# A change to a kernel

A Trainium2 kernel in raw Bass. Each change is traced through the code before it is run; then its result is given, and at the end why.

## The inputs

From the reference program:

~~~python
kernel_name = 'mk_conv_preact_d2_conv_nhwc128_4fff38'
~~~

The reference program's inputs, by name, type and shape:

~~~text
x: float32 [2, 128, 128, 128]
L0_conv_norm1_w: float32 [1]
L0_conv_norm1_b: float32 [1]
L0_conv_kqv_wr: float32 [3, 1, 8, 16, 8]
L0_conv_kqv_wi: float32 [3, 1, 8, 16, 8]
L0_conv_kqv_bias: float32 [3, 8]
L0_conv_kqv_sw: float32 [3, 8, 1]
L0_conv_kqv_sb: float32 [3, 8]
L0_conv_p_wr: float32 [8, 1, 32, 16]
L0_conv_p_wi: float32 [8, 1, 32, 16]
L0_conv_p_bias: float32 [1]
L0_conv_p_sw: float32 [1, 8]
L0_conv_p_sb: float32 [1]
L0_conv_attn_norm_w: float32 [1]
L0_conv_attn_norm_b: float32 [1]
L0_conv_norm2_w: float32 [4]
L0_conv_norm2_b: float32 [4]
L0_conv_mix_wr: float32 [2, 4, 4, 32, 16]
L0_conv_mix_wi: float32 [2, 4, 4, 32, 16]
L0_conv_mix_bias: float32 [2, 4]
L0_conv_mix_sw: float32 [2, 4, 4]
L0_conv_mix_sb: float32 [2, 4]
L0_conv_mon_w: float32 [4]
L0_conv_mon_b: float32 [4]
L1_conv_Wa1: float32 [128, 16]
L1_conv_ba1: float32 [16]
L1_conv_Wa2: float32 [128, 16]
L1_conv_ba2: float32 [16]
L1_conv_Wb1: float32 [128, 16]
L1_conv_bb1: float32 [16]
L1_conv_Wb2: float32 [128, 16]
L1_conv_bb2: float32 [16]
L1_conv_ln2_g: float32 [16]
L1_conv_ln2_b: float32 [16]
L1_conv_Wg: float32 [128, 128]
L1_conv_bg: float32 [128]
L1_conv_Wz: float32 [16, 128]
L1_conv_bz: float32 [128]
~~~

## The kernel

This version passes the check below. Parts that the changes do not touch are left out, as marked.

~~~python
from contextlib import ExitStack
import numpy as np
import concourse.bass as bass
from concourse import mybir
F32 = mybir.dt.float32
ALU = mybir.AluOpType
ACT = mybir.ActivationFunctionType
AX = mybir.AxisListType
BATCH = 2
N = 128
HW = N * N
HEADS = 8
KX, KY = 32, 16
CH = 8
TILE = 512
TILES = HW // TILE
C = 16
EPS = 1e-5
L0, L1 = 8.0, float(np.sqrt(128.0))
DC = L0 * L0
KX_ORDER = np.concatenate([np.arange(0, 16), -np.arange(1, 17)])
CONST_PARTS = [("fh", 128), ("fw", 128), ("inv1", 1024), ("inv2", 512), ("f2w", 32), ("f2h", 512),
               ("swap", 128), ("varw", 256), ("ident", 128), ("ones", 128), ("quad", 128), ("rho", 1), ("pair", 2)]
COL_PARTS = [("n2w", 1), ("n2b", 1), ("monw", 1), ("monb", 1), ("lng", 1),
             ("lnb", 1), ("kq", 256), ("mix", 512), ("mixrev", 64), ("skip", 256),
             ("wz", 256), ("wg", 128), ("wab", 256), ("bab", 2)]
VEC_PARTS = [("sw", 24), ("sb", 24), ("bias", 24), ("psw", 8), ("n1w", 1), ("n1b", 1), ("pbias", 1),
             ("psb", 1), ("anw", 1), ("anb", 1), ("pdc", 8), ("mixsb", 256), ("bg", 128), ("bz", 256)]
def spans(parts):
    at, out = 0, {}
    for name, n in parts:
        out[name] = slice(at, at + n)
        at += n
    return out, at
CONST, CONST_N = spans(CONST_PARTS)
COL, COL_N = spans(COL_PARTS)
VEC, VEC_N = spans(VEC_PARTS)
def inverse_rows(za, c):
    return za[:, :].rearrange("p (h r k) -> p k r h", r=2, k=KY)[:, 2 * c:2 * c + 2]
LEAD = 16
def features(za, u):
    return za[:, TILE * u:TILE * u + TILE].rearrange("p (j s b) -> p s j b", j=2, s=4)
class Units:
    def __init__(self, parts):
        self.at, self.n = {}, 0
        for name, n in parts:
            self.at[name] = self.n
            self.n += n
        assert self.n % 4 == 0, self.n
    def __call__(self, name, k=0):
        return self.at[name] + k
AU = Units([("st1", 32), ("st2", 8), ("xft", 4), ("xct", 2), ("pt", 2), ("inv0", 8), ("y", 32),
            ("inv1", 8), ("p1", 48), ("zh", 4), ("inv2", 8), ("p2", 32),
            ("x2t", 32), ("abx", 8), ("af", 4), ("lead", LEAD), ("znt", 4), ("zz", 32)])
VU = Units([("s1t", 1), ("sum", 2), ("sbc", 1), ("xft", 4), ("gram", 1), ("sc", 2), ("u", 2), ("fy", 2), ("inv0", 8),
            ("rows", 2), ("o0", 2), ("var0", 1), ("inv1", 8), ("h1t", 32), ("zh", 4), ("hc", 2), ("o1", 2), ("var1", 1),
            ("inv2", 8), ("gn2", 1), ("bias", 2), ("ab", 16), ("z", 4), ("gate", TILES - LEAD)])
def first_pass():
    order = []
    for g in range(TILES + 4):
        if g < TILES:
            order.append(("tile", g))
        if g >= 5 and g % 4 == 1:
            order.append(("fw", (g - 5) // 4))
        if g >= 7 and g % 4 == 3:
            order.append(("zf", (g - 7) // 4))
    return order
FIRST_PASS = first_pass()
def p1_unit(kind, k):
    return AU("p1", FIRST_PASS.index((kind, k)))
def added_by_dve(g):
    return (g + 1) // 3
def aby_unit(k):
    return VU("ab", k + max(0, k - 2))
def abt_unit(k):
    return VU("ab", min(k + 2, 7) + k + 1)
def tile_rows(image, g):
    at = 2048 * (g // 4)
    return image[:, at:at + 2048].rearrange("p (e q n) -> p e q n", e=2, q=4)[:, :, g % 4, :]
class Signal:
    def __init__(self, nc, ctx, name, per):
        self.sem, self.per = ctx.enter_context(nc.semaphore(name)), per
    def at(self, b, n):
        return b * self.per + n
    def full(self, b, unit):
        return b * self.per + unit + 1
    def free(self, b, unit):
        return b * self.per + unit + 1
    def emptied(self, b, unit):
        return b * self.per + unit + 5
def bc(ap, axis, n):
    v = ap.unsqueeze(axis)
    shape = list(v.shape)
    shape[axis] = n
    return v.to_broadcast(shape)
DVE_STEPS = 99
POOL_STEPS = 8
def build(nc, x, const, cols, vec, proj, kernels_dram, out):
    ctx = ExitStack()
    with ctx:
        def sb(name, n, parts=N):
            return ctx.enter_context(nc.sbuf_tensor(name, [parts, n], F32))
        def sig(name, per):
            return Signal(nc, ctx, name, per)
        big1, big2 = sb("big1", HW), sb("big2", HW)
        za, zb = sb("za", 4096), sb("zb", 4096)
        cst, col, vc = sb("cst", CONST_N), sb("col", COL_N), sb("vc", VEC_N)
        def K(name):
            return cst[:, CONST[name]]
        def W(name):
            return col[:, COL[name]]
        def B(name):
            return vc[:, VEC[name]]
        ident, ones = K("ident"), K("ones")
        inv1, f2h = K("inv1"), K("f2h")
        yw = big2[:, 0:8320].rearrange("p (a t) -> p a t", t=N)
        xh = [z_[:, at:at + 1024].rearrange("p (t w) -> p t w", w=N) for z_ in (za, zb) for at in (2048, 3072)]
        s2p = za[:, 0:2048].rearrange("p (j w) -> p j w", w=N)
        def part(n, size=1024):
            return big2[:, 1024 * n:1024 * n + size]
        xcg, xc, xs = part(0), part(1), part(2)
# ... lines 122 to 125 left out
        sc, prob, pt = part(8), part(9), part(10)
        wh = [part(11), part(12), part(4), part(5)]
        ul, fy = part(13), part(14)
# ... lines 129 to 140 left out
        xr = [za[:, 0:2048], za[:, 2048:4096]]
        h1w = sb("h1w", 4 * TILE)
        fwr = sb("fwr", 2 * TILE)
        sq = [h1w[:, 0:1024], h1w[:, 1024:2048]]
        imag = [zb[:, 1024 * i:1024 * i + 1024] for i in range(1, 4)] + [h1w[:, 0:1024]]
        s12, mr_bc, root = sb("s12", 256), sb("mr_bc", 256), sb("root", 128)
        fws, gram, sbc, tq, tu = (sb(n, m) for n, m in (("fws", 128), ("gram", 128), ("sbc", 128), ("tq", 128), ("tu", 128)))
        at_, bt, dmat, m1s = (sb(n, 128) for n in ("at", "bt", "dmat", "m1s"))
        diag, crow = sb("diag", 384), sb("crow", 128)
        gs, sm = sb("gs", 128), sb("sm", 64)
        bn = sb("bn", TILES * 6)
        wabs, wgs, wzs, bgs = sb("wabs", 256), sb("wgs", 128), sb("wzs", 256), sb("bgs", 128)
        mrt, mit, ccol, wsum = sb("mrt", 32), sb("mit", 32), sb("ccol", 8), sb("wsum", 8)
        pj, crt = big2[0:HEADS, 12288:14466], fwr[0:HEADS, 0:1024]
        tmp8, vr8 = big2[0:HEADS, 14848:15360], big2[0:HEADS, 15360:15872]
        banks_a = [ctx.enter_context(nc.psum_tensor(f"bank_a{i}", [N, TILE], F32)) for i in range(4)]
        banks_v = [ctx.enter_context(nc.psum_tensor(f"bank_v{i}", [N, TILE], F32)) for i in range(4)]
        def A(n):
            return banks_a[n % 4]
        def V(n):
            return banks_v[n % 4]
        loaded = sig("loaded", 0)
        set_lnb, set_pe, set_crt, set_step = (sig(n, 0) for n in ("set_lnb", "set_pe", "set_crt", "set_step"))
        tables_stored = sig("tables_stored", 0)
        act_full, act_done = sig("act_full", AU.n), sig("act_done", AU.n)
        vec_full, vec_done = sig("vec_full", VU.n), sig("vec_done", VU.n)
        dve_step, pool_step = sig("dve_step", DVE_STEPS), sig("pool_step", POOL_STEPS)
        root_ask, root_got = sig("root_ask", 7), sig("root_got", 9)
        x_in = [sig(f"x_in{j}", 16) for j in range(8)]
        xh_in = [sig(f"xh_in{s}", 64) for s in range(4)]
        squared, square_used = sig("squared", 16), sig("square_used", 16)
        sums_ready, gn_ready, fw_ready, diag_ready = (sig(n, 1) for n in ("sums_ready", "gn_ready", "fw_ready", "diag_ready"))
        gx_ready = sig("gx_ready", 8)
        xf_ready, xc_ready, low_ready = (sig(n, 1) for n in ("xf_ready", "xc_ready", "low_ready"))
        rh_t2, rh_ready, rh_used = sig("rh_t2", 8), sig("rh_ready", 8), sig("rh_used", 6)
# ... lines 176 to 185 left out
        def _(sync):
            def load_rows(b, k):
                sync.dma_start(big1[:, 2048 * k:2048 * k + 2048],
                               x[b, :, 16 * k:16 * k + 16].rearrange("t h w -> t (h w)")).then_inc(x_in[k].sem, 16)
            def load_tokens(b, j):
                sync.dma_start(xh[j % 4], x[b, 8 * j:8 * j + 8].rearrange("t h w -> h t w")).then_inc(xh_in[j % 4].sem, 16)
            sync.dma_start(cst[:, :], const).then_inc(loaded.sem, 16)
            sync.dma_start(col[:, :], cols).then_inc(loaded.sem, 16)
            sync.dma_start(vc[:, :], vec.to_broadcast([N, VEC_N])).then_inc(loaded.sem, 16)
            sync.dma_start(pj, proj).then_inc(loaded.sem, 16)
            for b in range(BATCH):
                for j in range(16):
                    if j >= 4:
                        sync.wait_ge(act_done.sem, act_done.emptied(b, AU("st1", 2 * j - 7)))
                    if j >= 4 or b == 0:
                        load_tokens(b, j)
                    if b == 0 and j % 2 == 1:
                        load_rows(b, j // 2)
                if b == 0:
                    sync.wait_ge(set_crt.sem, 1)
                    sync.dma_start(kernels_dram, crt).then_inc(tables_stored.sem, 16)
                    sync.wait_ge(tables_stored.sem, 16)
                for h in range(HEADS):
                    if h >= 4:
                        sync.wait_ge(wh_ready.sem, wh_ready.at(b, h - 3))
                        sync.wait_ge(wh_t2.sem, wh_t2.at(b, h - 3))
                    elif h == 0:
                        sync.wait_ge(xc_ready.sem, xc_ready.at(b, 1))
                    sync.dma_start(cri[h % 4], kernels_dram[h:h + 1, :].to_broadcast([N, 1024]))\
                        .then_inc(cri_in[h % 4].sem, 16)
                for j in range(8):
                    if j < 2:
                        sync.wait_ge(vec_full.sem, vec_full.full(b, VU("inv2", 7)))
                    else:
                        sync.wait_ge(x2_half.sem, x2_half.at(b, 4 * (j - 1)))
                    sync.dma_start(xr[j % 2], x[b, :, 16 * j:16 * j + 16].rearrange("t h w -> t (h w)"))\
                        .then_inc(xr_in[j % 2].sem, 16)
                if b + 1 < BATCH:
                    for k in range(4):
                        if k == 0:
                            sync.wait_ge(vec_done.sem, vec_done.emptied(b, VU("z", 3)))
                        elif k == 2:
                            sync.wait_ge(act_done.sem, act_done.emptied(b, AU("znt", 3)))
                        load_tokens(b + 1, k)
                for j in range(8):
                    sync.wait_ge(out_ready.sem, out_ready.at(b, 4 * (j + 1)))
                    sync.dma_start(out[b, :, 16 * j:16 * j + 16].rearrange("t h w -> t (h w)"),
                                   big2[:, 2048 * j:2048 * j + 2048]).then_inc(stored.sem if j < 5 else stored_high.sem, 16)
                    if b + 1 < BATCH:
                        load_rows(b + 1, j)
            sync.wait_ge(stored.sem, stored.at(BATCH, 16))
            sync.wait_ge(stored_high.sem, stored_high.at(BATCH, 16))
        @block.tensor
        def _(pe):
            mm, tr = nc.tensor.matmul, nc.tensor.transpose
            pe.wait_ge(loaded.sem, 64)
            pe.wait_ge(set_lnb.sem, 1)
            mm(banks_v[0][:, 0:256], m1s[:, :], W("wz"), start=True, stop=True).then_inc(set_pe.sem, 1)
            with pe.Fori(0, BATCH) as b:
                def inverse(k, coef):
                    for c in range(CH):
                        u = c // 2
                        bank = V(VU(f"inv{k}", u)) if c % 2 else A(AU(f"inv{k}", u))
                        if c % 2:
                            pe.wait_ge(vec_done.sem, vec_done.free(b, VU(f"inv{k}", u)))
                        else:
                            pe.wait_ge(act_done.sem, act_done.free(b, AU(f"inv{k}", u)))
                        mm(bank[:, :], coef[:, N * c:N * c + N], inv1[:, 512 * (c > 0):512 * (c > 0) + 512],
                           start=True, stop=True).then_inc(vec_full.sem if c % 2 else act_full.sem, 1)
                    pe.wait_ge(act_done.sem, act_done.emptied(b, AU(f"inv{k}", 3)))
                    pe.wait_ge(vec_done.sem, vec_done.emptied(b, VU(f"inv{k}", 3)))
                    for q in range(8):
                        u = 4 + q // 2
                        bank = V(VU(f"inv{k}", u)) if q % 2 else A(AU(f"inv{k}", u))
                        if q % 2:
                            pe.wait_ge(vec_done.sem, vec_done.free(b, VU(f"inv{k}", u)))
                        else:
                            pe.wait_ge(act_done.sem, act_done.free(b, AU(f"inv{k}", u)))
                        for j in range(4):
                            g = 4 * q + j
                            last = tr(bank[:, N * j:N * j + N], za[:, N * g:N * g + N], ident)
                        last.then_inc(vec_full.sem if q % 2 else act_full.sem, 1)
                    pe.wait_ge(act_done.sem, act_done.emptied(b, AU(f"inv{k}", 7)))
                    pe.wait_ge(vec_done.sem, vec_done.emptied(b, VU(f"inv{k}", 7)))
                def tile(unit, weights, image, g):
                    pe.wait_ge(act_done.sem, act_done.free(b, unit))
                    mm(A(unit)[:, :], weights, image[:, TILE * g:TILE * g + TILE], start=True, stop=False)
                    mm(A(unit)[:, :], zb[:, N * g:N * g + N], K("inv2"), start=False, stop=True)\
                        .then_inc(act_full.sem, 1)
                for q in range(16):
                    pe.wait_ge(xh_in[q % 4].sem, xh_in[q % 4].at(b, 16 * (q // 4 + 1)))
                    for r in range(2):
                        n = AU("st1", 2 * q + r)
                        pe.wait_ge(act_done.sem, act_done.free(b, n))
                        for j in range(4):
                            last = mm(A(n)[:, N * j:N * j + N], xh[q % 4][:, 4 * r + j, :], K("fh"),
                                      start=True, stop=True)
                        last.then_inc(act_full.sem, 1)
                n = VU("s1t")
                pe.wait_ge(act_done.sem, act_done.emptied(b, AU("st1", 31)))
                pe.wait_ge(vec_done.sem, vec_done.free(b, n))
                tr(V(n)[:, 0:N], yw[:, 0, :], ident).then_inc(vec_full.sem, 1)
                for k in range(2):
                    n = VU("sum", k)
                    if k:
                        pe.wait_ge(sums_ready.sem, sums_ready.at(b, 1))
                    else:
                        pe.wait_ge(vec_done.sem, vec_done.emptied(b, VU("s1t")))
                    pe.wait_ge(vec_done.sem, vec_done.free(b, n))
                    mm(V(n)[:, 0:N], ones, s12[:, N * k:N * k + N], start=True, stop=True).then_inc(vec_full.sem, 1)
                pe.wait_ge(fw_ready.sem, fw_ready.at(b, 1))
                for u in range(8):
                    n = AU("st2", u)
# ... lines 299 to 325 left out
                def gram_of(chunks):
                    for c in chunks:
                        last = mm(V(VU("gram"))[:, 0:N], zb[:, N * c:N * c + N], zb[:, N * c:N * c + N], start=c == 0, stop=c == 31)
                    if c == 31:
                        last.then_inc(vec_full.sem, 1)
                pe.wait_ge(xf_ready.sem, xf_ready.at(b, 1))
                pe.wait_ge(vec_done.sem, vec_done.free(b, VU("gram")))
# ... lines 333 to 415 left out
                def turn(g):
                    n = VU("h1t", g)
                    pe.wait_ge(act_done.sem, act_done.emptied(b, p1_unit("tile", g)))
                    pe.wait_ge(vec_done.sem, vec_done.free(b, n))
                    for j in range(4):
                        at = TILE * g + N * j
                        last = tr(V(n)[:, N * j:N * j + N], big2[:, at:at + N], ident)
                    last.then_inc(vec_full.sem, 1)
# ... lines 424 to 440 left out
                        pe.wait_ge(act_done.sem, act_done.emptied(b, p1_unit("fw", k)))
# ... lines 442 to 538 left out
                def gate(bank, g):
                    for j in range(4):
                        at = 2048 * (g // 4) + 1024 * (j // 2) + 256 * (g % 4) + N * (j % 2)
                        last = mm(bank[:, N * j:N * j + N], big1[:, at:at + N], wgs[:, :], start=True, stop=True)
                    return last
# ... lines 544 to 571 left out
        def _(act):
            act.wait_ge(loaded.sem, 64)
            with act.Fori(0, BATCH) as b:
                roots = [0]
                def square_root(n):
                    roots[0] += 1
                    act.wait_ge(root_ask.sem, root_ask.at(b, roots[0]))
                    nc.scalar.activation(root[:, 0:n], root[:, 0:n], ACT.Sqrt, bias=sm[:, 63:64])\
                        .then_inc(root_got.sem, 1)
                def inverse(k):
                    for u in range(4):
                        act.wait_ge(act_full.sem, act_full.full(b, AU(f"inv{k}", u)))
                        nc.scalar.activation(inverse_rows(za, 2 * u), A(AU(f"inv{k}", u))[:, :].rearrange("p (y r h) -> p y r h", y=2, r=2), ACT.Copy).then_inc(act_done.sem, 1)
                    for u in range(4, 8):
                        act.wait_ge(act_full.sem, act_full.full(b, AU(f"inv{k}", u)))
                        q = 2 * (u - 4)
                        nc.scalar.activation(zb[:, TILE * q:TILE * q + TILE], A(AU(f"inv{k}", u))[:, :], ACT.Copy).then_inc(act_done.sem, 1)
                for j in range(16):
                    if j % 2 == 0:
                        act.wait_ge(x_in[j // 2].sem, x_in[j // 2].at(b, 16))
                    if j >= 2:
                        act.wait_ge(square_used.sem, square_used.at(b, j - 1))
                    nc.scalar.activation(sq[j % 2], big1[:, 1024 * j:1024 * j + 1024], ACT.Square)\
                        .then_inc(squared.sem, 1)
                    for u in range(2 * j, 2 * j + 2):
                        n = AU("st1", u)
# ... lines 598 to 604 left out
                for u in range(8):
                    act.wait_ge(act_full.sem, act_full.full(b, AU("st2", u)))
                    nc.scalar.activation(zb[:, TILE * u:TILE * u + TILE], A(AU("st2", u))[:, :], ACT.Copy).then_inc(act_done.sem, 1)
                for u in range(4):
                    n = AU("xft", u)
                    act.wait_ge(act_full.sem, act_full.full(b, n))
                    if u == 0:
                        act.wait_ge(sums_ready.sem, sums_ready.at(b, 1))
                    nc.scalar.activation(features(za, 2 * u), A(n)[:, :].rearrange("p (s j b) -> p s j b", s=4, j=2),
                         ACT.Copy).then_inc(act_done.sem, 1)
                for u, dst in enumerate((xct, xst)):
                    act.wait_ge(act_full.sem, act_full.full(b, AU("xct", u)))
                    nc.scalar.activation(dst, A(AU("xct", u))[:, :], ACT.Copy).then_inc(act_done.sem, 1)
                act.wait_ge(score_ready.sem, score_ready.at(b, 1))
                nc.scalar.activation(sc, sc, ACT.Exp, scale=1.0 / 64).then_inc(exp_ready.sem, 1)
                for u in range(2):
                    act.wait_ge(act_full.sem, act_full.full(b, AU("pt", u)))
# ... lines 622 to 628 left out
                def mix(layer):
                    for u in range(2):
                        n = VU(f"o{layer}", u)
                        act.wait_ge(vec_full.sem, vec_full.full(b, n))
                        nc.scalar.activation(osq[:, 512 * u:512 * u + 512], V(n)[:, :], ACT.Square).then_inc(osq_ready.sem, 1)
                    n = VU(f"var{layer}")
                    act.wait_ge(vec_full.sem, vec_full.full(b, n))
                    nc.scalar.activation(root[:, :], V(n)[:, 0:N], ACT.Sqrt, bias=sm[:, 63:64]).then_inc(root_got.sem, 1)
                    inverse(layer + 1)
# ... lines 638 to 706 left out
        def _(pool):
            pool.wait_ge(loaded.sem, 64)
            tt = nc.gpsimd.tensor_tensor
            with pool.Fori(0, BATCH) as b:
                steps = [0]
                def link(ins):
                    steps[0] += 1
                    ins.then_inc(pool_step.sem, 1)
                    pool.wait_ge(pool_step.sem, pool_step.at(b, steps[0]))
                def gx(j):
                    v = big1[:, 2048 * j:2048 * j + 2048].rearrange("p (h w) -> p h w", w=N)
                    link(tt(v, v, bc(mr_bc[:, 0:N], 1, 16), ALU.subtract))
                    tt(v, v, bc(mr_bc[:, N:2 * N], 1, 16), ALU.mult).then_inc(gx_ready.sem, 1)
                pool.wait_ge(gn_ready.sem, gn_ready.at(b, 1))
                pool.wait_ge(act_done.sem, act_done.emptied(b, AU("st1", 31)))
                for j in range(2):
                    gx(j)
                pool.wait_ge(low_ready.sem, low_ready.at(b, 1))
                for h in range(HEADS):
                    if h >= 4:
                        pool.wait_ge(rh_ready.sem, rh_ready.at(b, h - 3))
                    tt(rt2[h % 4].rearrange("p (c t) -> p c t", t=N), xst.rearrange("p (c t) -> p c t", t=N),
                       bc(mit[:, :].rearrange("p (c h) -> p c h", h=HEADS)[:, :, h], 2, N), ALU.mult)\
                        .then_inc(rh_t2.sem, 1)
                for h in range(HEADS):
                    pool.wait_ge(cri_in[h % 4].sem, cri_in[h % 4].at(b, 16 * (h // 4 + 1)))
                    if h >= 4:
                        pool.wait_ge(wh_ready.sem, wh_ready.at(b, h - 3))
# ... lines 735 to 741 left out
                def mix(layer):
                    w = W("mix")[:, 256 * layer + 128:256 * layer + 256].rearrange("p (c i o) -> p c i o", c=CH, i=4)
                    src = hc.rearrange("p (c g i) -> p c g i", c=CH, i=4)
                    pool.wait_ge(vec_done.sem, vec_done.emptied(b, VU("hc", 1) if layer else VU("rows", 1)))
                    for i in range(1, 4):
                        tt(imag[i].rearrange("p (c g o) -> p c g o", c=CH, o=4), bc(src[:, :, :, i], 3, 4), bc(w[:, :, i, :], 2, 32),
                           ALU.mult).then_inc(mixed_pool.sem, 1)
# ... lines 749 to 766 left out
        def _(dve):
# ... lines 768 to 770 left out
            def step(ins):
                count[0] += 1
                ins.then_inc(set_step.sem, 1)
                dve.wait_ge(set_step.sem, count[0])
# ... lines 775 to 827 left out
            step(ts(B("mixsb"), B("mixsb"), DC, None, ALU.mult))
            step(ts(wzs[:, :], W("wz"), W("lng"), None, ALU.mult))
            dve.wait_ge(set_pe.sem, 1)
            step(stt(B("bz"), B("bz"), 4.0, banks_v[0][:, 0:256], ALU.mult, ALU.add))
            for k in range(2):
                at = slice(N * k, N * k + N)
                step(stt(wzs[:, at], B("bz")[:, at], K("pair")[:, k:k + 1], wzs[:, at], ALU.mult, ALU.add))
# ... lines 835 to 849 left out
            with dve.Fori(0, BATCH) as b:
                steps, roots = [0], [0]
                def link(ins):
                    steps[0] += 1
                    ins.then_inc(dve_step.sem, 1)
                    dve.wait_ge(dve_step.sem, dve_step.at(b, steps[0]))
                def link_done(ins, n):
                    ins.then_inc(vec_done.sem, 1)
                    dve.wait_ge(vec_done.sem, vec_done.emptied(b, n))
                def inverse_root(dst, n):
                    roots[0] += 1
                    dve.wait_ge(root_got.sem, root_got.at(b, roots[0]))
                    link(v.reciprocal(dst, root[:, 0:n]))
                def inverse(k):
                    for u in range(4):
                        dve.wait_ge(vec_full.sem, vec_full.full(b, VU(f"inv{k}", u)))
                        v.tensor_copy(inverse_rows(za, 2 * u + 1),
                                           V(VU(f"inv{k}", u))[:, :].rearrange("p (y r h) -> p y r h", y=2, r=2)).then_inc(vec_done.sem, 1)
                    for u in range(4, 8):
                        dve.wait_ge(vec_full.sem, vec_full.full(b, VU(f"inv{k}", u)))
                        q = 2 * (u - 4) + 1
                        v.tensor_copy(zb[:, TILE * q:TILE * q + TILE], V(VU(f"inv{k}", u))[:, :]).then_inc(vec_done.sem, 1)
                for j in range(16):
                    dve.wait_ge(squared.sem, squared.at(b, j + 1))
                    red(s2p[:, j, :], sq[j % 2].rearrange("p (h w) -> p w h", w=N), AX.X, ALU.add)\
                        .then_inc(square_used.sem, 1)
                dve.wait_ge(square_used.sem, square_used.at(b, 16))
                dve.wait_ge(stored_high.sem, stored_high.at(b, 16))
                s1, s2 = s12[:, 0:N], s12[:, N:2 * N]
                red(s2, s2p.rearrange("p j w -> p w j"), AX.X, ALU.add).then_inc(sums_ready.sem, 1)
                dve.wait_ge(vec_full.sem, vec_full.full(b, VU("s1t")))
                link_done(ts(s1, V(VU("s1t"))[:, 0:N], N / L0, None, ALU.mult), VU("s1t"))
                for k in range(2):
                    n = VU("sum", k)
                    dve.wait_ge(vec_full.sem, vec_full.full(b, n))
                    link_done(red(gs[:, 32 * k:32 * k + 32], V(n)[:, 0:N].rearrange("p (g q) -> p g q", q=4), AX.X, ALU.add), n)
                link(ts(gs[:, 0:64], gs[:, 0:64], 1.0 / (4 * HW), None, ALU.mult))
                link(tt(gs[:, 64:96], gs[:, 0:32], gs[:, 0:32], ALU.mult))
                tt(root[:, 0:32], gs[:, 32:64], gs[:, 64:96], ALU.subtract).then_inc(root_ask.sem, 1)
                mean, rstd = mr_bc[:, 0:N], mr_bc[:, N:2 * N]
                link(v.tensor_copy(mean.rearrange("p (g q) -> p g q", q=4), bc(gs[:, 0:32], 2, 4)))
                inverse_root(gs[:, 64:96], 32)
                v.tensor_copy(rstd.rearrange("p (g q) -> p g q", q=4), bc(gs[:, 64:96], 2, 4)).then_inc(gn_ready.sem, 1)
                dve.wait_ge(gn_ready.sem, gn_ready.at(b, 1))
                link(tt(tq[:, :], mean, ident, ALU.mult))
                link(red(sm[:, 10:11], tq[:, :], AX.X, ALU.add))
# ... lines 896 to 899 left out
                dve.wait_ge(act_done.sem, act_done.emptied(b, AU("st1", 31)))
# ... lines 901 to 920 left out
                dve.wait_ge(vec_full.sem, vec_full.full(b, VU("sbc")))
                link_done(v.tensor_copy(sbc[:, :], V(VU("sbc"))[:, 0:N]), VU("sbc"))
# ... lines 923 to 929 left out
                dve.wait_ge(vec_done.sem, vec_done.emptied(b, VU("xft", 3)))
                dve.wait_ge(act_done.sem, act_done.emptied(b, AU("xft", 3)))
                xf = za[:, :].rearrange("p (a b) -> p a b", b=64)
                def f(a0, a1, b0, b1):
                    return xf[:, a0:a1, b0:b1].rearrange("p a b -> p b a")
# ... lines 935 to 958 left out
                        dve.wait_ge(vec_full.sem, vec_full.full(b, VU("sc", 0)))
# ... lines 960 to 964 left out
                dve.wait_ge(vec_full.sem, vec_full.full(b, VU("gram")))
# ... lines 966 to 970 left out
                    dve.wait_ge(vec_full.sem, vec_full.full(b, VU("sc", u)))
# ... lines 972 to 975 left out
                def weigh(h):
                    dve.wait_ge(cri_in[h % 4].sem, cri_in[h % 4].at(b, 16 * (h // 4 + 1)))
                    if h >= 4:
                        dve.wait_ge(wh_used.sem, wh_used.at(b, h - 3))
                    tt(plane(wh[h % 4]), plane(xc), bc(cri[h % 4][:, 0:512].rearrange("p (y k) -> p y k", k=KX), 2, 2), ALU.mult)\
                        .then_inc(wh_real.sem, 1)
                def value(h):
                    dve.wait_ge(wh_real.sem, wh_real.at(b, h + 1))
                    dve.wait_ge(wh_t2.sem, wh_t2.at(b, h + 1))
                    tt(wh[h % 4], wh[h % 4], t2[h % 4], ALU.add).then_inc(wh_ready.sem, 1)
# ... lines 986 to 1007 left out
                    dve.wait_ge(vec_full.sem, vec_full.full(b, VU("fy", u)))
                    at = slice(512 * u, 512 * u + 512)
                    tt(fy[:, at], V(VU("fy", u))[:, :], ul[:, at], ALU.add).then_inc(vec_done.sem, 1)
                inverse(0)
                def statistics(src, unit, beside=None):
                    for g in range(TILES):
                        if beside:
                            beside(g)
                        dve.wait_ge(act_done.sem, act_done.emptied(b, unit(g)))
                        ins = v.bn_stats(bn[:, 6 * g:6 * g + 6], src[:, TILE * g:TILE * g + TILE])
                    link(ins)
                    v.memset(gs[:, 100:101], 0.0)
                    link(v.bn_aggr(sm[:, 18:20], bn[:, :]))
# ... lines 1021 to 1048 left out
                    def product(dst, i, part):
                        at = COL["mix"].start + 256 * layer + 128 * part
                        w = col[:, at:at + 128].rearrange("p (c i o) -> p c i o", c=CH, i=4)
                        return tt(dst.rearrange("p (c g o) -> p c g o", c=CH, o=4), bc(src[:, :, :, i], 3, 4),
                                  bc(w[:, :, i, :], 2, 32), ALU.mult)
# ... lines 1054 to 1081 left out
                def skip(g):
                    j, at = g // 4, slice(TILE * g, TILE * g + TILE)
                    if g % 4 == 0:
                        dve.wait_ge(xr_in[j % 2].sem, xr_in[j % 2].at(b, 16 * (j // 2 + 1)))
                    stt(big1[:, at], big1[:, at], ay, xr[j % 2][:, TILE * (g % 4):TILE * (g % 4) + TILE],
                        ALU.mult, ALU.add).then_inc(x2_half.sem, 1)
# ... lines 1088 to 1166 left out
def constants():
    n, k31, ky = np.arange(N), np.arange(1, 32), np.arange(KY)
    def cos(k):
        return np.cos(2 * np.pi * (np.outer(n, np.atleast_1d(k)) % N) / N)
    def sin(k):
        return np.sin(2 * np.pi * (np.outer(n, np.atleast_1d(k)) % N) / N)
    lx = np.where(KX_ORDER == 0, L0, L1)
    ly = np.where(ky == 0, L0, L1)
    t = {}
    t["fh"] = np.concatenate([L0 * cos(0), L1 * cos(k31), L1 * sin(k31), L0 * cos(32), L0 * sin(32), np.zeros((N, 63))],
                             1) / N
    t["fw"] = np.concatenate([L0 * cos(0), L1 * cos(k31), L0 * cos(32), L1 * sin(k31),
                              0 * cos(0), L1 * sin(k31), L0 * sin(32), -L1 * cos(k31)], 1) / N
    c, s = cos(KX_ORDER), sin(KX_ORDER)
    step = np.stack([np.stack([c.T, s.T], 1), np.stack([-s.T, c.T], 1)]) / lx[None, :, None, None]
    inv1 = np.zeros((2, 2, 2, KX, 2, 2, N))
    for y in range(2):
        inv1[:, y, :, :, y] = step
    inv1[0, 0, :, KX - 1, 0] *= 2
    t["inv1"] = inv1.reshape(2, N, 512).transpose(1, 0, 2).reshape(N, 1024)
    weight = (np.where(ky == 0, 1.0, 2.0) / ly)[:, None]
    inv2 = np.zeros((4, 2, KY, 4, N))
    for j in range(4):
        inv2[j, 0, :, j], inv2[j, 1, :, j] = cos(ky).T * weight, -sin(ky).T * weight
    t["inv2"] = inv2.reshape(N, 512)
    t["f2w"] = np.stack([cos(ky) * ly, -sin(ky) * ly], 2).reshape(N, 32) / N
    f2h = np.zeros((N, 2, 2, 2, 2, KX))
    for y in range(2):
        f2h[:, y, 0, y, 0], f2h[:, y, 0, y, 1] = c * lx, -s * lx
        f2h[:, y, 1, y, 0], f2h[:, y, 1, y, 1] = s * lx, c * lx
    t["f2h"] = f2h.reshape(N, 512) / N
    swap = np.zeros((2, 2, KX, 2, 2, KX))
    for y in range(2):
        swap[y, 1, :, y, 0], swap[y, 0, :, y, 1] = -np.eye(KX), np.eye(KX)
    t["swap"] = swap.reshape(N, N)
    varw = np.zeros((2, 2, 2, KX))
    varw[:] = 2 / (lx * L1) ** 2
    varw[0, 0] = 1 / (lx * L0) ** 2
    varw[0, 0, :, KX - 1] *= 2
    varw[0, 0, :, 0] = 0
    t["varw"] = np.repeat(varw.reshape(2, N).T, N, 1)
    t["ident"], t["ones"] = np.eye(N), np.ones((N, N))
    t["quad"] = np.kron(np.eye(N // 4), np.full((4, 4), 0.25))
    t["rho"] = np.tile(np.where(KX_ORDER == 0, 1.0, 0.5), 4)[:, None]
    t["pair"] = np.kron(np.tile(np.eye(2), (4, 1)), np.ones((C, 1))) / (4 * C)
    return np.concatenate([t[name].reshape(N, size) for name, size in CONST_PARTS], 1).astype(np.float32)
def on_modes(w):
    m1, m2 = w.shape[-2:]
    out = np.zeros((2,) + w.shape[:-2] + (KY, KX), w.dtype)
    for i, k in enumerate(KX_ORDER):
        for r, q in enumerate((k, -k)):
            if -(m1 // 2) <= q < m1 // 2:
                out[r][..., :m2, i] = w[..., q % m1, :]
    return out
def chunked(w):
    v = np.stack([w, w], -2)
    return np.moveaxis(v.reshape(w.shape[:-2] + (CH, N)), (-1, -2), (0, 1))
def lay_out(i):
    l0 = {k[8:]: np.asarray(v) for k, v in i.items() if k.startswith("L0_conv_")}
    l1 = {k[8:]: np.asarray(v) for k, v in i.items() if k.startswith("L1_conv_")}
    f = np.float32
    cols = np.zeros((N, COL_N), f)
    def put(name, a):
        cols[:, COL[name]] = a.reshape(N, -1)
    for name, a in (("n2w", "norm2_w"), ("n2b", "norm2_b"), ("monw", "mon_w"), ("monb", "mon_b")):
        put(name, np.tile(l0[a], N // 4))
    put("lng", np.tile(l1["ln2_g"], N // C))
    put("lnb", np.tile(l1["ln2_b"], N // C))
    kq = [chunked(on_modes(l0[a][0:2, 0])[r])[:, 0:4] for a in ("kqv_wr", "kqv_wi") for r in range(2)]
    put("kq", np.stack(kq, 1).transpose(0, 1, 3, 2, 4))
    mix = np.stack([on_modes(l0["mix_wr"]), on_modes(l0["mix_wi"])])
    mixed = chunked(mix)
    put("mix", mixed[:, :, :, 0].transpose(0, 3, 2, 1, 4, 5))
    put("mixrev", mixed[:, 0, :, 1].transpose(0, 2, 1, 3, 4))
    skip, wz = np.zeros((N, 2, N), f), np.zeros((N, 2, N), f)
    for g in range(N // 4):
        for layer in range(2):
            skip[4 * g:4 * g + 4, layer, 4 * g:4 * g + 4] = l0["mix_sw"][layer].T
    for j in range(8):
        wz[C * j:C * j + C, j % 2] = l1["Wz"]
    put("skip", skip)
    put("wz", wz)
    put("wg", l1["Wg"])
    put("wab", np.concatenate([l1[k] for k in 4 * ("Wa1", "Wb1") + 4 * ("Wa2", "Wb2")], 1))
    put("bab", np.stack([np.concatenate([l1[k] for k in 4 * pair]) for pair in (("ba1", "bb1"), ("ba2", "bb2"))], 1))
    vec = {"sw": l0["kqv_sw"], "sb": l0["kqv_sb"], "bias": l0["kqv_bias"], "psw": l0["p_sw"], "n1w": l0["norm1_w"],
           "n1b": l0["norm1_b"], "pbias": l0["p_bias"], "psb": l0["p_sb"], "anw": l0["attn_norm_w"],
           "anb": l0["attn_norm_b"], "pdc": l0["p_wr"][:, 0, 0, 0], "mixsb": np.tile(l0["mix_sb"], (1, N // 4)),
           "bg": l1["bg"], "bz": np.tile(l1["bz"], 2)}
    vec = np.concatenate([vec[name].reshape(1, n) for name, n in VEC_PARTS], 1)
    modes = [on_modes(a) for a in (l0["p_wr"][:, 0], l0["p_wi"][:, 0], l0["kqv_wr"][2, 0], l0["kqv_wi"][2, 0])]
    proj = np.concatenate([m[0].reshape(HEADS, 512) for m in modes] + [m[1][:, 0] for m in modes]
                          + [l0["kqv_sw"][2].reshape(HEADS, 1), l0["p_sw"].reshape(HEADS, 1)], 1)
    return cols, vec, proj
def kernel(**inputs):
    import concourse.bacc as bacc
    from concourse.bass_utils import run_bass_kernel_spmd as run
    nc = bacc.Bacc("TRN2", target_bir_lowering=False, num_devices=1)
    cols, vec, proj = lay_out(inputs)
    arrays = {"x": np.ascontiguousarray(inputs["x"]), "const": constants(), "cols": cols, "vec": vec, "proj": proj}
    aps = [nc.dram_tensor(k, a.shape, F32, kind="ExternalInput").ap() for k, a in arrays.items()]
    tables = nc.dram_tensor("head_tables", (HEADS, 1024), F32, kind="Internal").ap()
    out = nc.dram_tensor("out", (BATCH, N, N, N), F32, kind="ExternalOutput").ap()
    build(nc, *aps, tables, out)
    return run(nc, [arrays], core_ids=[0]).results[0]["out"]
~~~

## The check

Each version is built for the chip and then run in the instruction-level simulator with its race detector on. The run must end, and the outputs must be finite and agree with the reference within bounds. A version can fail by a data race, a semaphore race, a deadlock, NaN or inf, wrong values, a read of memory that it has not written, or a refusal by the build. The simulator fills memory that was never written with NaN and refuses most reads of bytes that still belong to an earlier tile.

## Change 1, to the kernel above

~~~diff
--- before.py
+++ after.py
@@ -19,7 +19,7 @@
 L0, L1 = 8.0, float(np.sqrt(128.0))
 DC = L0 * L0
 KX_ORDER = np.concatenate([np.arange(0, 16), -np.arange(1, 17)])
-CONST_PARTS = [("fh", 128), ("fw", 128), ("inv1", 1024), ("inv2", 512), ("f2w", 32), ("f2h", 512),
+CONST_PARTS = [("fh", 65), ("onecol", 63), ("fw", 128), ("inv1", 1024), ("inv2", 512), ("f2w", 32), ("f2h", 512),
                ("swap", 128), ("varw", 256), ("ident", 128), ("ones", 128), ("quad", 128), ("rho", 1), ("pair", 2)]
 COL_PARTS = [("n2w", 1), ("n2b", 1), ("monw", 1), ("monb", 1), ("lng", 1),
              ("lnb", 1), ("kq", 256), ("mix", 512), ("mixrev", 64), ("skip", 256),
@@ -52,7 +52,7 @@
 AU = Units([("st1", 32), ("st2", 8), ("xft", 4), ("xct", 2), ("pt", 2), ("inv0", 8), ("y", 32),
             ("inv1", 8), ("p1", 48), ("zh", 4), ("inv2", 8), ("p2", 32),
             ("x2t", 32), ("abx", 8), ("af", 4), ("lead", LEAD), ("znt", 4), ("zz", 32)])
-VU = Units([("s1t", 1), ("sum", 2), ("sbc", 1), ("xft", 4), ("gram", 1), ("sc", 2), ("u", 2), ("fy", 2), ("inv0", 8),
+VU = Units([("s2", 1), ("s12t", 1), ("sum", 1), ("sbc", 1), ("xft", 4), ("gram", 1), ("sc", 2), ("u", 2), ("fy", 2), ("inv0", 8),
             ("rows", 2), ("o0", 2), ("var0", 1), ("inv1", 8), ("h1t", 32), ("zh", 4), ("hc", 2), ("o1", 2), ("var1", 1),
             ("inv2", 8), ("gn2", 1), ("bias", 2), ("ab", 16), ("z", 4), ("gate", TILES - LEAD)])
 def first_pass():
@@ -95,7 +95,7 @@
     return v.to_broadcast(shape)
 DVE_STEPS = 99
 POOL_STEPS = 8
-def build(nc, x, const, cols, vec, proj, kernels_dram, out):
+def build(nc, x, const, places, cols, vec, proj, kernels_dram, out):
     ctx = ExitStack()
     with ctx:
         def sb(name, n, parts=N):
@@ -115,7 +115,7 @@
         inv1, f2h = K("inv1"), K("f2h")
         yw = big2[:, 0:8320].rearrange("p (a t) -> p a t", t=N)
         xh = [z_[:, at:at + 1024].rearrange("p (t w) -> p t w", w=N) for z_ in (za, zb) for at in (2048, 3072)]
-        s2p = za[:, 0:2048].rearrange("p (j w) -> p j w", w=N)
+        s2s = zb[:, 0:TILE]
         def part(n, size=1024):
             return big2[:, 1024 * n:1024 * n + size]
         xcg, xc, xs = part(0), part(1), part(2)
@@ -141,7 +141,8 @@
         xr = [za[:, 0:2048], za[:, 2048:4096]]
         h1w = sb("h1w", 4 * TILE)
         fwr = sb("fwr", 2 * TILE)
-        sq = [h1w[:, 0:1024], h1w[:, 1024:2048]]
+        place = fwr[:, 0:TILE]
+        sq = [h1w[:, 0:1024], h1w[:, 1024:2048], za[:, 0:1024], za[:, 1024:2048]]
         imag = [zb[:, 1024 * i:1024 * i + 1024] for i in range(1, 4)] + [h1w[:, 0:1024]]
         s12, mr_bc, root = sb("s12", 256), sb("mr_bc", 256), sb("root", 128)
         fws, gram, sbc, tq, tu = (sb(n, m) for n, m in (("fws", 128), ("gram", 128), ("sbc", 128), ("tq", 128), ("tu", 128)))
@@ -151,8 +152,8 @@
         bn = sb("bn", TILES * 6)
         wabs, wgs, wzs, bgs = sb("wabs", 256), sb("wgs", 128), sb("wzs", 256), sb("bgs", 128)
         mrt, mit, ccol, wsum = sb("mrt", 32), sb("mit", 32), sb("ccol", 8), sb("wsum", 8)
-        pj, crt = big2[0:HEADS, 12288:14466], fwr[0:HEADS, 0:1024]
-        tmp8, vr8 = big2[0:HEADS, 14848:15360], big2[0:HEADS, 15360:15872]
+        pj, crt = big2[0:HEADS, 8448:10626], big2[0:HEADS, 12288:13312]
+        tmp8, vr8 = big2[0:HEADS, 10752:11264], big2[0:HEADS, 11264:11776]
         banks_a = [ctx.enter_context(nc.psum_tensor(f"bank_a{i}", [N, TILE], F32)) for i in range(4)]
         banks_v = [ctx.enter_context(nc.psum_tensor(f"bank_v{i}", [N, TILE], F32)) for i in range(4)]
         def A(n):
@@ -161,15 +162,15 @@
             return banks_v[n % 4]
         loaded = sig("loaded", 0)
         set_lnb, set_pe, set_crt, set_step = (sig(n, 0) for n in ("set_lnb", "set_pe", "set_crt", "set_step"))
-        tables_stored = sig("tables_stored", 0)
+        tables_stored, place_in = sig("tables_stored", 0), sig("place_in", 16)
         act_full, act_done = sig("act_full", AU.n), sig("act_done", AU.n)
         vec_full, vec_done = sig("vec_full", VU.n), sig("vec_done", VU.n)
         dve_step, pool_step = sig("dve_step", DVE_STEPS), sig("pool_step", POOL_STEPS)
         root_ask, root_got = sig("root_ask", 7), sig("root_got", 9)
         x_in = [sig(f"x_in{j}", 16) for j in range(8)]
         xh_in = [sig(f"xh_in{s}", 64) for s in range(4)]
-        squared, square_used = sig("squared", 16), sig("square_used", 16)
-        sums_ready, gn_ready, fw_ready, diag_ready = (sig(n, 1) for n in ("sums_ready", "gn_ready", "fw_ready", "diag_ready"))
+        squared, square_used = sig("squared", 16), sig("square_used", 7)
+        gn_ready, fw_ready, diag_ready = (sig(n, 1) for n in ("gn_ready", "fw_ready", "diag_ready"))
         gx_ready = sig("gx_ready", 8)
         xf_ready, xc_ready, low_ready = (sig(n, 1) for n in ("xf_ready", "xc_ready", "low_ready"))
         rh_t2, rh_ready, rh_used = sig("rh_t2", 8), sig("rh_ready", 8), sig("rh_used", 6)
@@ -197,11 +198,13 @@
                 for j in range(16):
                     if j >= 4:
                         sync.wait_ge(act_done.sem, act_done.emptied(b, AU("st1", 2 * j - 7)))
+                        sync.wait_ge(squared.sem, squared.at(b, j - 3))
                     if j >= 4 or b == 0:
                         load_tokens(b, j)
-                    if b == 0 and j % 2 == 1:
-                        load_rows(b, j // 2)
                 if b == 0:
+                    sync.dma_start(place, places).then_inc(place_in.sem, 16)
+                    for k in range(8):
+                        load_rows(b, k)
                     sync.wait_ge(set_crt.sem, 1)
                     sync.dma_start(kernels_dram, crt).then_inc(tables_stored.sem, 16)
                     sync.wait_ge(tables_stored.sem, 16)
@@ -221,6 +224,7 @@
                     sync.dma_start(xr[j % 2], x[b, :, 16 * j:16 * j + 16].rearrange("t h w -> t (h w)"))\
                         .then_inc(xr_in[j % 2].sem, 16)
                 if b + 1 < BATCH:
+                    sync.dma_start(place, places).then_inc(place_in.sem, 16)
                     for k in range(4):
                         if k == 0:
                             sync.wait_ge(vec_done.sem, vec_done.emptied(b, VU("z", 3)))
@@ -240,7 +244,7 @@
             mm, tr = nc.tensor.matmul, nc.tensor.transpose
             pe.wait_ge(loaded.sem, 64)
             pe.wait_ge(set_lnb.sem, 1)
-            mm(banks_v[0][:, 0:256], m1s[:, :], W("wz"), start=True, stop=True).then_inc(set_pe.sem, 1)
+            mm(banks_v[3][:, 0:256], m1s[:, :], W("wz"), start=True, stop=True).then_inc(set_pe.sem, 1)
             with pe.Fori(0, BATCH) as b:
                 def inverse(k, coef):
                     for c in range(CH):
@@ -272,27 +276,38 @@
                     mm(A(unit)[:, :], weights, image[:, TILE * g:TILE * g + TILE], start=True, stop=False)
                     mm(A(unit)[:, :], zb[:, N * g:N * g + N], K("inv2"), start=False, stop=True)\
                         .then_inc(act_full.sem, 1)
+                def square_sums(k):
+                    pe.wait_ge(squared.sem, squared.at(b, 2 * k + 2))
+                    for j in range(4):
+                        src = sq[(2 * k + j // 2) % 4][:, TILE * (j % 2):TILE * (j % 2) + TILE]
+                        last = mm(V(VU("s2"))[32 * j:32 * j + 32, :], K("onecol")[:, 31 - k:63 - k], src, start=k == 0,
+                                  stop=k == 7, skip_group_check=True)
+                    last.then_inc(square_used.sem if k < 7 else vec_full.sem, 1)
+                pe.wait_ge(vec_done.sem, vec_done.free(b, VU("s2")))
                 for q in range(16):
                     pe.wait_ge(xh_in[q % 4].sem, xh_in[q % 4].at(b, 16 * (q // 4 + 1)))
                     for r in range(2):
                         n = AU("st1", 2 * q + r)
                         pe.wait_ge(act_done.sem, act_done.free(b, n))
                         for j in range(4):
-                            last = mm(A(n)[:, N * j:N * j + N], xh[q % 4][:, 4 * r + j, :], K("fh"),
+                            last = mm(A(n)[:, N * j:N * j + N], xh[q % 4][:, 4 * r + j, :], cst[:, 0:N],
                                       start=True, stop=True)
                         last.then_inc(act_full.sem, 1)
-                n = VU("s1t")
+                    if q % 2 == 0 and q >= 2:
+                        square_sums(q // 2 - 1)
+                square_sums(7)
+                n = VU("s12t")
                 pe.wait_ge(act_done.sem, act_done.emptied(b, AU("st1", 31)))
                 pe.wait_ge(vec_done.sem, vec_done.free(b, n))
-                tr(V(n)[:, 0:N], yw[:, 0, :], ident).then_inc(vec_full.sem, 1)
-                for k in range(2):
-                    n = VU("sum", k)
-                    if k:
-                        pe.wait_ge(sums_ready.sem, sums_ready.at(b, 1))
-                    else:
-                        pe.wait_ge(vec_done.sem, vec_done.emptied(b, VU("s1t")))
-                    pe.wait_ge(vec_done.sem, vec_done.free(b, n))
-                    mm(V(n)[:, 0:N], ones, s12[:, N * k:N * k + N], start=True, stop=True).then_inc(vec_full.sem, 1)
+                tr(V(n)[:, 0:N], yw[:, 0, :], ident)
+                pe.wait_ge(vec_done.sem, vec_done.emptied(b, VU("s2")))
+                pe.wait_ge(place_in.sem, place_in.at(b, 16))
+                for i in range(4):
+                    last = mm(V(n)[:, N:2 * N], place[:, N * i:N * i + N], s2s[:, N * i:N * i + N], start=i == 0, stop=i == 3)
+                last.then_inc(vec_full.sem, 1)
+                n = VU("sum")
+                pe.wait_ge(vec_done.sem, vec_done.emptied(b, VU("s12t")))
+                mm(V(n)[:, 0:2 * N], ones, s12[:, :], start=True, stop=True).then_inc(vec_full.sem, 1)
                 pe.wait_ge(fw_ready.sem, fw_ready.at(b, 1))
                 for u in range(8):
                     n = AU("st2", u)
@@ -587,11 +602,10 @@
                         q = 2 * (u - 4)
                         nc.scalar.activation(zb[:, TILE * q:TILE * q + TILE], A(AU(f"inv{k}", u))[:, :], ACT.Copy).then_inc(act_done.sem, 1)
                 for j in range(16):
-                    if j % 2 == 0:
-                        act.wait_ge(x_in[j // 2].sem, x_in[j // 2].at(b, 16))
-                    if j >= 2:
-                        act.wait_ge(square_used.sem, square_used.at(b, j - 1))
-                    nc.scalar.activation(sq[j % 2], big1[:, 1024 * j:1024 * j + 1024], ACT.Square)\
+                    act.wait_ge(xh_in[j % 4].sem, xh_in[j % 4].at(b, 16 * (j // 4 + 1)))
+                    if j >= 4:
+                        act.wait_ge(square_used.sem, square_used.at(b, j // 2 - 1))
+                    nc.scalar.activation(sq[j % 4].rearrange("p (t w) -> p t w", w=N), xh[j % 4], ACT.Square)\
                         .then_inc(squared.sem, 1)
                     for u in range(2 * j, 2 * j + 2):
                         n = AU("st1", u)
@@ -608,8 +622,6 @@
                 for u in range(4):
                     n = AU("xft", u)
                     act.wait_ge(act_full.sem, act_full.full(b, n))
-                    if u == 0:
-                        act.wait_ge(sums_ready.sem, sums_ready.at(b, 1))
                     nc.scalar.activation(features(za, 2 * u), A(n)[:, :].rearrange("p (s j b) -> p s j b", s=4, j=2),
                          ACT.Copy).then_inc(act_done.sem, 1)
                 for u, dst in enumerate((xct, xst)):
@@ -714,11 +726,11 @@
                     ins.then_inc(pool_step.sem, 1)
                     pool.wait_ge(pool_step.sem, pool_step.at(b, steps[0]))
                 def gx(j):
+                    pool.wait_ge(x_in[j].sem, x_in[j].at(b, 16))
                     v = big1[:, 2048 * j:2048 * j + 2048].rearrange("p (h w) -> p h w", w=N)
                     link(tt(v, v, bc(mr_bc[:, 0:N], 1, 16), ALU.subtract))
                     tt(v, v, bc(mr_bc[:, N:2 * N], 1, 16), ALU.mult).then_inc(gx_ready.sem, 1)
                 pool.wait_ge(gn_ready.sem, gn_ready.at(b, 1))
-                pool.wait_ge(act_done.sem, act_done.emptied(b, AU("st1", 31)))
                 for j in range(2):
                     gx(j)
                 pool.wait_ge(low_ready.sem, low_ready.at(b, 1))
@@ -828,7 +840,7 @@
             step(ts(B("mixsb"), B("mixsb"), DC, None, ALU.mult))
             step(ts(wzs[:, :], W("wz"), W("lng"), None, ALU.mult))
             dve.wait_ge(set_pe.sem, 1)
-            step(stt(B("bz"), B("bz"), 4.0, banks_v[0][:, 0:256], ALU.mult, ALU.add))
+            step(stt(B("bz"), B("bz"), 4.0, banks_v[3][:, 0:256], ALU.mult, ALU.add))
             for k in range(2):
                 at = slice(N * k, N * k + N)
                 step(stt(wzs[:, at], B("bz")[:, at], K("pair")[:, k:k + 1], wzs[:, at], ALU.mult, ALU.add))
@@ -869,20 +881,17 @@
                         dve.wait_ge(vec_full.sem, vec_full.full(b, VU(f"inv{k}", u)))
                         q = 2 * (u - 4) + 1
                         v.tensor_copy(zb[:, TILE * q:TILE * q + TILE], V(VU(f"inv{k}", u))[:, :]).then_inc(vec_done.sem, 1)
-                for j in range(16):
-                    dve.wait_ge(squared.sem, squared.at(b, j + 1))
-                    red(s2p[:, j, :], sq[j % 2].rearrange("p (h w) -> p w h", w=N), AX.X, ALU.add)\
-                        .then_inc(square_used.sem, 1)
-                dve.wait_ge(square_used.sem, square_used.at(b, 16))
                 dve.wait_ge(stored_high.sem, stored_high.at(b, 16))
+                dve.wait_ge(vec_full.sem, vec_full.full(b, VU("s2")))
+                v.tensor_copy(s2s, V(VU("s2"))[:, :]).then_inc(vec_done.sem, 1)
                 s1, s2 = s12[:, 0:N], s12[:, N:2 * N]
-                red(s2, s2p.rearrange("p j w -> p w j"), AX.X, ALU.add).then_inc(sums_ready.sem, 1)
-                dve.wait_ge(vec_full.sem, vec_full.full(b, VU("s1t")))
-                link_done(ts(s1, V(VU("s1t"))[:, 0:N], N / L0, None, ALU.mult), VU("s1t"))
-                for k in range(2):
-                    n = VU("sum", k)
-                    dve.wait_ge(vec_full.sem, vec_full.full(b, n))
-                    link_done(red(gs[:, 32 * k:32 * k + 32], V(n)[:, 0:N].rearrange("p (g q) -> p g q", q=4), AX.X, ALU.add), n)
+                n = VU("s12t")
+                dve.wait_ge(vec_full.sem, vec_full.full(b, n))
+                ts(s1, V(n)[:, 0:N], N / L0, None, ALU.mult)
+                link_done(v.tensor_copy(s2, V(n)[:, N:2 * N]), n)
+                n = VU("sum")
+                dve.wait_ge(vec_full.sem, vec_full.full(b, n))
+                link_done(red(gs[:, 0:64], V(n)[:, 0:256].rearrange("p (g q) -> p g q", q=4), AX.X, ALU.add), n)
                 link(ts(gs[:, 0:64], gs[:, 0:64], 1.0 / (4 * HW), None, ALU.mult))
                 link(tt(gs[:, 64:96], gs[:, 0:32], gs[:, 0:32], ALU.mult))
                 tt(root[:, 0:32], gs[:, 32:64], gs[:, 64:96], ALU.subtract).then_inc(root_ask.sem, 1)
@@ -1173,8 +1182,7 @@
     lx = np.where(KX_ORDER == 0, L0, L1)
     ly = np.where(ky == 0, L0, L1)
     t = {}
-    t["fh"] = np.concatenate([L0 * cos(0), L1 * cos(k31), L1 * sin(k31), L0 * cos(32), L0 * sin(32), np.zeros((N, 63))],
-                             1) / N
+    t["fh"] = np.concatenate([L0 * cos(0), L1 * cos(k31), L1 * sin(k31), L0 * cos(32), L0 * sin(32)], 1) / N
     t["fw"] = np.concatenate([L0 * cos(0), L1 * cos(k31), L0 * cos(32), L1 * sin(k31),
                               0 * cos(0), L1 * sin(k31), L0 * sin(32), -L1 * cos(k31)], 1) / N
     c, s = cos(KX_ORDER), sin(KX_ORDER)
@@ -1209,7 +1217,14 @@
     t["quad"] = np.kron(np.eye(N // 4), np.full((4, 4), 0.25))
     t["rho"] = np.tile(np.where(KX_ORDER == 0, 1.0, 0.5), 4)[:, None]
     t["pair"] = np.kron(np.tile(np.eye(2), (4, 1)), np.ones((C, 1))) / (4 * C)
+    t["onecol"] = np.zeros((N, 63))
+    t["onecol"][:, 31] = 1
     return np.concatenate([t[name].reshape(N, size) for name, size in CONST_PARTS], 1).astype(np.float32)
+def token_places():
+    place = np.zeros((N, 4, N), np.float32)
+    for token in range(N):
+        place[32 * (token % 16 // 4) + token // 16, token % 4, token] = 1
+    return place.reshape(N, 4 * N)
 def on_modes(w):
     m1, m2 = w.shape[-2:]
     out = np.zeros((2,) + w.shape[:-2] + (KY, KX), w.dtype)
@@ -1263,7 +1278,7 @@
     from concourse.bass_utils import run_bass_kernel_spmd as run
     nc = bacc.Bacc("TRN2", target_bir_lowering=False, num_devices=1)
     cols, vec, proj = lay_out(inputs)
-    arrays = {"x": np.ascontiguousarray(inputs["x"]), "const": constants(), "cols": cols, "vec": vec, "proj": proj}
+    arrays = {"x": np.ascontiguousarray(inputs["x"]), "const": constants(), "places": token_places(), "cols": cols, "vec": vec, "proj": proj}
     aps = [nc.dram_tensor(k, a.shape, F32, kind="ExternalInput").ap() for k, a in arrays.items()]
     tables = nc.dram_tensor("head_tables", (HEADS, 1024), F32, kind="Internal").ap()
     out = nc.dram_tensor("out", (BATCH, N, N, N), F32, kind="ExternalOutput").ap()
~~~

### Trace

1. Hunks in order.
   - `CONST_PARTS`: `fh` 65 plus `onecol` 63.
   - `VU`: `s2` 0, `s12t` 1, `sum` 2, `sbc` 3 replace `s1t`, `sum` x2, `sbc`.
   - `build` takes `places`. `s2p` goes; `s2s` = `zb[:, 0:512]`.
   - `place` = `fwr[:, 0:512]`. `sq` gains `za[:, 0:2048]` as two slots.
   - `pj`, `crt`, `tmp8`, `vr8` move inside or into `big2`.
   - `place_in` is added, `square_used` has 7 per batch, `sums_ready` is gone.
   - Sync: a wait on `squared`, the place DMA, row loads after the token loop.
   - PE: setup product in bank_v3, `square_sums`, the placing matmuls, one `sum`.
   - ACT squares `xh`, and its `sums_ready` wait goes. Pool waits on `x_in` and loses the `st1` wait.
   - DVE: the reductions are replaced by PSUM copies. Host: `onecol`, `token_places`, `arrays`.

2. Constants. 65 + 63 = 128, so later offsets stay. `cst[:, 0:N]` now has a one in row-constant column 65 + 31 = 96. Does that reach data? `yw` is 8320 = 65 * 128 columns, so only 65 of each 128 have a place there. The evacuation lines are left out, but they filled the same 65 before. Column 96 is not among them.

3. Arithmetic of `square_sums`. `K("onecol")[:, 31 - k:63 - k]` is 32 wide: k=0 takes 31:63, k=7 takes 24:56. Its one sits at local column k, so output row 32j + k gets the sum over partitions (h). The source is chunk 2k + j//2, half j%2, so column N*i + w belongs to token 16k + 4j + i. `token_places` puts token at row `32 * (token % 16 // 4) + token // 16` and block `token % 4`. For token 127 that is row 96+7, block 3, matching k=7, j=3, i=3. Rows k≥8 of each quadrant are products with zero columns, hence written zeros. The result is [t, w], as the old `s2` was.

4. PSUM flags. Four outputs at partitions 0, 32, 64, 96 of bank_v0, with `start=k == 0`. The Trainium skill's PSUM page gives the zero region as bank times the quadrants written, so the start of j=1 leaves quadrant 0 alone. M=32 fills its quadrant and 512 fp32 is one bank. Start partition 96 is a listed column tile. In bank_v1 the transpose fills 0:128, then the placing group starts over 128:256. `first_mm` clears bits, not data, and nothing accumulates on the transpose later. Legal.

5. Slot reuse in `sq`. ACT j=4 waits `square_used` 1 (k=0 read chunks 0, 1), j=6 waits 2, and j=15 waits 6 (k=5 read chunks 10, 11; slot 3 held 11). Increments are 7 per batch for k<7, and k=7 goes to `vec_full`. Per-batch 7 agrees. PE waits `squared` 2k+2 before reading: 2 at k=0, 16 at k=7.

6. Can the loop lock? PE calls k=0 after q=2, needing squares 0 and 1; ACT reaches square 1 after evacuating units 0, 1. ACT j=4 needs k=0, already behind q=2. PE q=4 needs the second load of slot 0; sync asks `squared` 1 and unit 1 emptied. At the end, ACT j=14 needs 6 (k=5, after q=12), PE k=6 needs square 14, and k=7 needs 16, which ACT j=15 gives since its own wait is 6. No cycle.

7. `xh` now has two readers. Sync for load j waits emptied unit 2j-7, the second unit of chunk j-4, and `squared` j-3, which includes square j-4. For j=4: unit 1 and one square. j=15: unit 23 and 12 squares. ACT waits `xh_in[j % 4]` at 16*(j//4+1), the right load. Closed.

8. Unit counts for V. 1+1+1+1 equals 1+2+1. `emptied` is unit+5 and `free` unit+1, so four initial increments are implied. The DVE `s2` copy makes 5, `s12t` makes 6, which `link_done` and PE both wait for, and `sum` makes 7. `s1` has no increment, but its `ts` precedes the incrementing copy on strict-FIFO VectorE, and both outputs are used only after the wait. `sum` has no `free` wait: 6 already exceeds 3. In batch 1, `free(1, s2)` is the emptying of the last bank_v0 unit. `red` of 256 columns by 4 gives 64 sums, 0:32 and 32:64.

9. Setup in bank_v3. PE may start writing bank_v0 while DVE reads the product, now in another bank. The next write of bank_v3 is `sbc`. It follows PE's waits on the `s2` and `s12t` copies, which DVE does after setup. Ordered.

10. `s2s` in `zb[0:512]`. Slots of `xh` begin at 2048. PE reads it after `emptied(b, s2)`. ACT overwrites it at `st2`, after `act_full` from a later PE matmul. In batch 1 the DVE copy follows PE's batch-1 products, which follow ACT's squares, hence both engines' batch-0 work.

11. Removed waits. `sums_ready` guarded `s2p` in `za`; now PE reads `za[0:2048]`, and `act_full` of `xft` follows that in PE order. DVE's `stored_high` wait precedes the `s2` copy, which PE awaits before `st2`, so the guard still reaches ACT, and through `gn_ready` the Pool. Pool's `st1` wait protected `big1` from ACT's squaring, which no longer reads it. All eight `gx` calls (POOL_STEPS is 8, one link each) now wait for `x_in[j]`, so batch 0's late row loads are covered.

12. `place`. `fwr` no longer holds `crt`, so the first DMA meets no setup data. PE waits `place_in` 16, then 32. The second DMA is issued after `x2_half` 24 and `inv2` full, beyond the `p1` stage where the `fw` units run. It precedes PE's batch-1 wait and follows its batch-0 wait. Any later use of `fwr` is in lines left out.

13. `big2` moves. `pj` 8448:10626, `tmp8` 10752:11264, `vr8` 11264:11776, `crt` 12288:13312: disjoint and above `yw`'s 8320. `crt` lies in `part(12)`, a `wh` slot. Does `weigh` overwrite it before the store? `weigh` waits `cri_in`, whose DMAs follow the wait on `tables_stored` 16. Closed for `wh`. Whether a left-out alias (`rt2`, `rh`) shares `part(12)` is not visible.

14. Batch turn of `za[0:2048]`. ACT writes `sq[2]` in batch 1 after `xh_in[2]`, whose DMA followed `vec_done` of `z` 3 and `act_done` of `znt` 3. The printed `xr` reads of DVE lie before `z`. A tail reader of this region in the left-out output stage cannot be excluded, but none is printed. No tail use of the same slot's `h1w` companions is likely.

15. Weighing. Row mapping, slot counts, banks and waits agree. Leftover risk is hidden aliasing of `part(12)` or of `za[0:2048]`, which would be a data race. The riskiest new access is the `crt` store from `big2` 12288:13312, closed by `sync.wait_ge(tables_stored.sem, 16)` before the `cri` loads. The forecast is a pass.

Verdict before the run: it passes the check (chance of passing: 77 in 100).

### Result

The version passed the check.

## Why change 1 passed

A near version failed with a data race:

~~~text
PsumBankConflict: PSUM bank conflict (core 0): DVE READ(bank_v0) and the earlier PE WRITE(bank_v0) both use PSUM bank 4, partitions 0-31, and nothing orders them: the earlier instruction is PE instruction #26 and engine DVE is only synchronized with PE instructions through #1.
Prior Instruction I-330 :  PE Matmult wait:S[squared]>=R[PE_tmp_327] out=[dt.float32@bank_v0_set:[[512, 32], [1, 512]]] in=[dt.float32@h1w_set:[[2048, 128], [1, 512]], dt.float32@cst_set+96:[[3107, 128], [1, 32]]] start_tensor_calc=True stop_tensor_calc=False tile_size=(128, 32) tile_position=(0, 0) 
[cut]
~~~

From that version to this one:

~~~diff
--- before.py
+++ after.py
@@ -245,5 +245,5 @@
             pe.wait_ge(loaded.sem, 64)
             pe.wait_ge(set_lnb.sem, 1)
-            mm(banks_v[0][:, 0:256], m1s[:, :], W("wz"), start=True, stop=True).then_inc(set_pe.sem, 1)
+            mm(banks_v[3][:, 0:256], m1s[:, :], W("wz"), start=True, stop=True).then_inc(set_pe.sem, 1)
             with pe.Fori(0, BATCH) as b:
                 def inverse(k, coef):
@@ -841,5 +841,5 @@
             step(ts(wzs[:, :], W("wz"), W("lng"), None, ALU.mult))
             dve.wait_ge(set_pe.sem, 1)
-            step(stt(B("bz"), B("bz"), 4.0, banks_v[0][:, 0:256], ALU.mult, ALU.add))
+            step(stt(B("bz"), B("bz"), 4.0, banks_v[3][:, 0:256], ALU.mult, ALU.add))
             for k in range(2):
                 at = slice(N * k, N * k + N)
~~~

The easiest place to break is bank_v0 at the first trip. `square_sums` is new, and its k=0 matmul writes bank_v0 (`VU("s2")` is unit 0) while the token loop is still running. It waits for `squared` and `vec_done.free(b, VU("s2"))`. In the near version these did not order it with DVE's setup read of `banks_v[0][:, 0:256]`.

The message names that pair: a DVE read of bank_v0, and the PE matmul I-330 on partitions 0-31, with weights at `cst_set+96`. That is 65 + 31, the k=0 slice of `onecol`. DVE was synchronized with PE only through #1, and the matmul is #26.

Here the setup product and its `stt` use `banks_v[3]`. By the printed units, bank_v3 is next written for `sbc`, unit 3. PE reaches it after `vec_done.emptied(b, VU("s12t"))`, which needs DVE's in-loop copies, and those follow the setup `step` waits.

In the kernel before the change bank_v0 was safe: its first loop write, `s1t`, came after `st1` 31. ACT got there only through `square_used`, which DVE raised inside the loop, after setup.

The deciding rule is the message's: two engines on one bank and partitions 0-31 need an order. The Trainium skill's PSUM page says the same per bank and quadrant.

The trace in hindsight. The forecast was right. Step 9 decided it: it asked whether PE may write bank_v0 while DVE reads the setup product, and closed it with the move to bank_v3 and the waits on the `s2` and `s12t` copies. The near version's message confirms that this was the real danger. Steps 12, 13 and 14 rested on left-out lines: later uses of `fwr`, other names over `part(12)`, and readers of `za[0:2048]` in the output stage. Step 14 also guessed about `h1w`. The pass settles these doubts for the simulator's run; a chip run is not run.

To carry over. When a change makes the first loop write to a PSUM bank earlier, check that bank for setup reads by another engine, and find which wait, perhaps one just removed, used to order them.
